# Second-pass products recast as split float32r matmuls in reused SBUF slots, with a reordered, staggered late phase

A Trainium2 kernel in raw Bass, reviewed for correctness before it was run.

## The reference

~~~python
import numpy as np
import jax
import jax.numpy as jnp
def _softmax(x, axis=-1):
    return jax.nn.softmax(x, axis=axis)
def _gelu(x):
    return jax.nn.gelu(x, approximate=True)
def _silu(x):
    return jax.nn.silu(x)
def _sigmoid(x):
    return jax.nn.sigmoid(x)
def _layernorm(x, axis=-1, eps=1e-05):
    m = jnp.mean(x, axis=axis, keepdims=True)
    v = jnp.var(x, axis=axis, keepdims=True)
    return (x - m) / jnp.sqrt(v + eps)
def _scatter_add(tgt, idx, src, axis=0):
    return tgt.at[idx].add(src)
def _segment_sum(src, seg, n):
    return jax.ops.segment_sum(src, seg, n)
kernel_name = 'mk_adj_preln_d1_adj_r2_9e448b'
def setup_inputs(seed: int=0):
    np.random.seed(seed)
    _w = jnp.asarray
    def _rec_inputs():
        import jax
        import jax.numpy as jnp
        _gk = jax.random.key(seed)
        x = -0.000929 + 1 * jax.random.normal(jax.random.fold_in(_gk, 1), (8192, 128), jnp.float32)
        _a = jax.random.bernoulli(jax.random.fold_in(_gk, 2), 0.000244141, (8192, 8192))
        _a = jnp.logical_or(_a, jnp.eye(8192, dtype=bool))
        _af = _a.astype(jnp.float32)
        _af = _af * jax.random.uniform(jax.random.fold_in(_gk, 3), (8192, 8192), jnp.float32, 0.05, 1)
        adj = _af
        return (x, adj)
    x, adj = _rec_inputs()
    def _L0_gnn_setup():
        import jax, jax.numpy as jnp
        import numpy as np
        N, IN_DIM, OUT_DIM = (4096, 128, 128)
        key = jax.random.key(seed)
        k1, k2, k3, k4 = jax.random.split(key, 4)
        X = jax.random.normal(k1, (N, IN_DIM), dtype=jnp.float32)
        A = jax.random.uniform(k2, (N, N), dtype=jnp.float32)
        bound = 1.0 / np.sqrt(IN_DIM)
        W = jax.random.uniform(k3, (OUT_DIM, IN_DIM), minval=-bound, maxval=bound, dtype=jnp.float32)
        b = jax.random.uniform(k4, (OUT_DIM,), minval=-bound, maxval=bound, dtype=jnp.float32)
        return {'X': X, 'A': A, 'W': W, 'b': b}
    _L0_gnn_all = _L0_gnn_setup()
    _L0_gnn_in = {k: v for k, v in _L0_gnn_all.items() if k in ('W', 'b')}
    del _L0_gnn_all
    return {'x': x, 'adj': adj, 'L0_gnn_W': _L0_gnn_in['W'], 'L0_gnn_b': _L0_gnn_in['b']}
def reference(x, adj, L0_gnn_W, L0_gnn_b):
    import jax
    import jax.numpy as jnp
    def _L0_gnn_ref(X, A, W, b):
        import jax, jax.numpy as jnp
        import numpy as np
        N, IN_DIM, OUT_DIM = (4096, 128, 128)
        n = A.shape[0]
        A_hat = A + jnp.eye(n, dtype=A.dtype)
        d_inv_sqrt = A_hat.sum(axis=1) ** (-0.5)
        A_norm = d_inv_sqrt[:, None] * A_hat * d_inv_sqrt[None, :]
        H = A_norm @ X
        return H @ W.T + b
    h = jnp.maximum(_layernorm(x, axis=-1), 0.0)
    x = x + _L0_gnn_ref(h, adj, L0_gnn_W, L0_gnn_b)
    return x
_drawn_inputs = setup_inputs
def setup_inputs(seed=0):
    import zlib
    import numpy as np
    out = dict(_drawn_inputs(seed))
    spreads = {}
    factors = {}
    for name, (base, spread) in spreads.items():
        noise = np.random.default_rng([zlib.crc32(name.encode()), seed]).standard_normal(out[name].shape)
        drawn = base * np.exp(spread * noise) if base else spread * noise
        out[name] = jnp.asarray(drawn.astype(out[name].dtype))
    for name, factor in factors.items():
        out[name] = (out[name] * factor).astype(out[name].dtype)
    return out
~~~

## The kernel before

This version passed the check below.

~~~python
import concourse.bass as bass
from concourse import mybir
from concourse.alu_op_type import AluOpType as ALU
from contextlib import ExitStack
P = 128
D = 128
TILES = 4
STRIP = TILES * P
BAND = 3
SLOTS = 14
BANKS = 6
LAG = 2
EPS = 1e-5
def plan(n_strips):
    loads, steps, number = [], [], {}
    def load(i, j, again):
        number[i, j, again] = len(loads)
        loads.append((i, j, again))
    def product(i, j, again):
        group = i + n_strips * again
        first = (j == i + BAND + 1) if again else (j == 0)
        last = j == n_strips - 1 or (not again and j == i + BAND)
        steps.append(("product", number[i, j, again], group, first, last))
    for s in range(n_strips):
        for j in list(range(s + BAND + 1, n_strips)) + list(range(s, min(s + BAND + 1, n_strips))) + list(range(s)):
            load(s, j, False)
        for j in range(s):
            if j == max(s - LAG, 0):
                steps.append(("row sums", s))
            product(s, j, False)
        if s == 0:
            steps.append(("row sums", s))
        for i in range(max(s - BAND, 0), s + 1):
            product(i, s, False)
    tail = [("output", e) for e in range(BAND + 1)]
    for i in range(n_strips - BAND - 1):
        for j in range(i + BAND + 1, n_strips):
            load(i, j, True)
            product(i, j, True)
            if tail:
                steps.append(tail.pop(0))
        tail.append(("output", BAND + 1 + i))
    steps += tail
    LOAD_US, SUM_US, PRODUCT_US = 2.6, 2.4, 3.5
    used = {step[1] for step in steps if step[0] == "product"}
    landed, freed, holder, slots, before = {}, {}, [None] * SLOTS, [], []
    at, clock = 0, 0.0
    for n, (i, j, again) in enumerate(loads):
        slot = min(range(SLOTS), key=lambda k: -1 if holder[k] is None else freed.get(holder[k], 1e9))
        old = holder[slot]
        assert old is None or old in freed
        slots.append(slot)
        before.append(old)
        holder[slot] = n
        start = max(landed.get(n - 1, 0.0), freed.get(old, 0.0))
        landed[n] = start + LOAD_US
        if n not in used:
            freed[n] = landed[n] + SUM_US
        while at < len(steps):
            kind, what = steps[at][:2]
            if kind == "product":
                if what not in landed:
                    break
                clock = max(clock, landed[what]) + PRODUCT_US
                freed[what] = clock
            elif kind == "row sums":
                if (what + 1) * n_strips - 1 not in landed:
                    break
                clock = max(clock, landed[(what + 1) * n_strips - 1] + 2 * SUM_US)
            at += 1
    return loads, steps, slots, before
def preln_gcn_kernel(nc, x, adj, wT, b, out):
    F32 = mybir.dt.float32
    ACT = mybir.ActivationFunctionType
    NS = x.shape[0] // STRIP
    FIRST_PASS = NS * NS
    RETAKEN = NS - BAND - 1
    loads, steps, slot_of, held_before = plan(NS)
    x_v = x.rearrange("(s p a) d -> s p (a d)", p=P, a=TILES)
    out_v = out.rearrange("(s p a) d -> s p (a d)", p=P, a=TILES)
    sum_step = {}
    for s in range(NS):
        for k in range(NS):
            sum_step[s * NS + k] = s * (NS - 1) + max(k, 1)
    product_step = {}
    for step in steps:
        if step[0] == "product":
            product_step[step[1]] = len(product_step) + 1
    fill = []
    for n, k in enumerate(slot_of):
        fill.append(1 + slot_of[:n].count(k))
    group_end = {}
    for step in steps:
        if step[0] == "product" and step[4]:
            group_end[step[2]] = product_step[step[1]]
    with ExitStack() as ctx:
        def sb(name, shape):
            return ctx.enter_context(nc.sbuf_tensor(name, shape, F32))
        def sem(name):
            return ctx.enter_context(nc.semaphore(name))
        block_sb = sb("block_sb", [P, SLOTS, TILES, STRIP])
        g_sb = sb("g_sb", [P, NS, TILES, D])
        part_sb = sb("part_sb", [P, RETAKEN, STRIP])
        acc_sb = sb("acc_sb", [P, TILES * STRIP])
        half_sb = sb("half_sb", [P, 2 * STRIP])
        fold_sb = sb("fold_sb", [P, 2, STRIP])
        ht_sb = sb("ht_sb", [P, 2, STRIP])
        y_sb = sb("y_sb", [P, 2, TILES, D])
        xres_sb = sb("xres_sb", [P, 2, TILES, D])
        scratch_sb = sb("scratch_sb", [P, D])
        wT_sb = sb("wT_sb", [P, D])
        bias_sb = sb("bias_sb", [P, D])
        ident_sb = sb("ident_sb", [P, P])
        ones_sb = sb("ones_sb", [P, 1])
        power_sb = sb("power_sb", [P, TILES])
        sum_sb = sb("sum_sb", [P, NS, TILES])
        negmean_sb = sb("negmean_sb", [P, NS, TILES])
        square_sb = sb("square_sb", [P, NS, TILES])
        var_sb = sb("var_sb", [P, NS, TILES])
        rstd_sb = sb("rstd_sb", [P, NS, TILES])
        shift_sb = sb("shift_sb", [P, NS, TILES])
        rows_sb = sb("rows_sb", [P, NS, TILES])
        dinv_sb = sb("dinv_sb", [P, NS, TILES])
        h_ps = [ctx.enter_context(nc.psum_tensor(f"h_ps{k}", [P, STRIP], F32)) for k in range(BANKS)]
        rows_ps = ctx.enter_context(nc.psum_tensor("rows_ps", [P, 512], F32))
        y_ps = ctx.enter_context(nc.psum_tensor("y_ps", [P, TILES, D], F32))
        block_loaded = [sem(f"block_loaded{k}") for k in range(SLOTS)]
        x_loaded = [sem(f"x_loaded{s}") for s in range(NS)]
        weights_loaded = sem("weights_loaded")
        bias_loaded = sem("bias_loaded")
        xres_loaded = [sem(f"xres_loaded{k}") for k in range(2)]
        ident_zeroed = sem("ident_zeroed")
        ident_ready = sem("ident_ready")
        ones_ready = sem("ones_ready")
        power_ready = sem("power_ready")
        ln_summed = sem("ln_summed")
        ln_centred = sem("ln_centred")
        ln_squared = sem("ln_squared")
        ln_var = sem("ln_var")
        ln_rstd = sem("ln_rstd")
        ln_scale = sem("ln_scale")
        h_ready = sem("h_ready")
        diagonal_added = sem("diagonal_added")
        sums_done = sem("sums_done")
        halves_done = sem("halves_done")
        folded = sem("folded")
        rows_summed = sem("rows_summed")
        rows_copied = sem("rows_copied")
        dinv_ready = sem("dinv_ready")
        g_ready = sem("g_ready")
        products_done = sem("products_done")
        parts_taken = sem("parts_taken")
        wholes_taken = sem("wholes_taken")
        outputs_done = sem("outputs_done")
        outputs_scaled = sem("outputs_scaled")
        xres_biased = sem("xres_biased")
        residual_added = sem("residual_added")
        stored = [sem(f"stored{k}") for k in range(2)]
        block = ctx.enter_context(nc.Block())
        @block.sync
        def _(sp):
            def load_x(s):
                sp.dma_start(g_sb[:, s].rearrange("p a d -> p (a d)"), x_v[s]).then_inc(x_loaded[s], 16)
            load_x(0)
            for n, (i, j, again) in enumerate(loads):
                old = held_before[n]
                if old is not None:
                    if old < FIRST_PASS:
                        sp.wait_ge(sums_done, sum_step[old])
                    if old in product_step:
                        sp.wait_ge(products_done, product_step[old])
                sp.dma_start(block_sb[:, slot_of[n]], adj[i, j]).then_inc(block_loaded[slot_of[n]], 16)
                if n == 1:
                    sp.dma_start(wT_sb[:], wT).then_inc(weights_loaded, 16)
                if n % 2 == 0 and 1 + n // 2 < NS:
                    load_x(1 + n // 2)
        @block.vector
        def _(dve):
            nc.vector.memset(ones_sb[:], 1.0).then_inc(ones_ready, 1)
            halves_seen = 0
            for s in range(NS):
                for k in range(NS):
                    n = s * NS + k
                    tile = block_sb[:, slot_of[n]]
                    dve.wait_ge(block_loaded[slot_of[n]], 16 * fill[n])
                    if loads[n][0] == loads[n][1]:
                        if s == 0:
                            dve.wait_ge(ident_ready, 1)
                        diagonal = tile.rearrange("p a (c q) -> p (a c) q", q=P)[:, 0:TILES * TILES:TILES + 1]
                        nc.vector.tensor_tensor(diagonal, diagonal, ident_sb[:, None, :].to_broadcast([P, TILES, P]),
                                                ALU.add).then_inc(diagonal_added, 1)
                        dve.wait_ge(diagonal_added, s + 1)
                    flat = tile.rearrange("p a i -> p (a i)")
                    if k == 0:
                        continue
                    if k == 1:
                        before = block_sb[:, slot_of[n - 1]].rearrange("p a i -> p (a i)")
                        if s > 0:
                            dve.wait_ge(halves_done, s)
                    else:
                        before = acc_sb[:]
                        dve.wait_ge(sums_done, sum_step[n] - 1)
                    nc.vector.tensor_tensor(acc_sb[:], before, flat, ALU.add).then_inc(sums_done, 1)
                dve.wait_ge(sums_done, (s + 1) * (NS - 1))
                nc.vector.tensor_tensor(half_sb[:], acc_sb[:, 0:2 * STRIP], acc_sb[:, 2 * STRIP:4 * STRIP],
                                        ALU.add).then_inc(halves_done, 1)
                dve.wait_ge(halves_done, s + 1)
                if s >= 2:
                    dve.wait_ge(rows_summed, s - 1)
                nc.vector.tensor_tensor(fold_sb[:, s % 2], half_sb[:, 0:STRIP], half_sb[:, STRIP:2 * STRIP],
                                        ALU.add).then_inc(folded, 1)
                dve.wait_ge(folded, s + 1)
            for i in range(RETAKEN):
                e = BAND + 1 + i
                dve.wait_ge(products_done, group_end[NS + i])
                dve.wait_ge(parts_taken, i + 1)
                dve.wait_ge(outputs_done, e - 1)
                nc.vector.tensor_tensor(ht_sb[:, e % 2], h_ps[(NS + i) % BANKS][:], part_sb[:, i],
                                        ALU.add).then_inc(wholes_taken, 1)
        @block.tensor
        def _(pe):
            pe.wait_ge(ones_ready, 1)
            for step in steps:
                if step[0] == "row sums":
                    s = step[1]
                    pe.wait_ge(folded, s + 1)
                    if s >= 1:
                        pe.wait_ge(rows_copied, s)
                    for a in range(TILES):
                        last = nc.tensor.matmul(rows_ps[:, a:a + 1], fold_sb[:, s % 2, a * P:(a + 1) * P], ones_sb[:],
                                                start=True, stop=True)
                    last.then_inc(rows_summed, 1)
                elif step[0] == "product":
                    _, n, group, first, last_of_group = step
                    i, j, again = loads[n]
                    pe.wait_ge(block_loaded[slot_of[n]], 16 * fill[n])
                    if i == j:
                        pe.wait_ge(diagonal_added, i + 1)
                    pe.wait_ge(g_ready, j + 1)
                    if first and group >= BANKS:
                        old = group - BANKS
                        if old < NS:
                            pe.wait_ge(parts_taken, old + 1)
                        else:
                            pe.wait_ge(wholes_taken, old - NS + 1)
                    for a in range(TILES):
                        mm = nc.tensor.matmul(h_ps[group % BANKS][:], g_sb[:, j, a], block_sb[:, slot_of[n], a],
                                              start=first and a == 0, stop=last_of_group and a == TILES - 1)
                    mm.then_inc(products_done, 1)
                else:
                    e = step[1]
                    if e == 0:
                        pe.wait_ge(weights_loaded, 16)
                    if e <= BAND:
                        pe.wait_ge(parts_taken, RETAKEN + e + 1)
                    else:
                        pe.wait_ge(wholes_taken, e - BAND)
                    if e >= 1:
                        pe.wait_ge(outputs_scaled, e)
                    for a in range(TILES):
                        mm = nc.tensor.matmul(y_ps[:, a], ht_sb[:, e % 2, a * P:(a + 1) * P], wT_sb[:],
                                              start=True, stop=True)
                    mm.then_inc(outputs_done, 1)
        strip_of_output = list(range(RETAKEN, NS)) + list(range(RETAKEN))
        @block.scalar
        def _(act):
            def layernorm_relu(s):
                act.wait_ge(x_loaded[s], 16)
                for a in range(TILES):
                    if s + a > 0:
                        act.wait_ge(ln_summed, s * TILES + a)
                    nc.scalar.activation(scratch_sb[:], g_sb[:, s, a], ACT.Copy,
                                         accum_out=sum_sb[:, s, a:a + 1]).then_inc(ln_summed, 1)
                act.wait_ge(ln_summed, (s + 1) * TILES)
                act.wait_ge(ln_centred, s + 1)
                for a in range(TILES):
                    if s + a > 0:
                        act.wait_ge(ln_squared, s * TILES + a)
                    nc.scalar.activation(scratch_sb[:], g_sb[:, s, a], ACT.Square, bias=negmean_sb[:, s, a:a + 1],
                                         accum_out=square_sb[:, s, a:a + 1]).then_inc(ln_squared, 1)
                act.wait_ge(ln_squared, (s + 1) * TILES)
                act.wait_ge(ln_scale, s + 1)
                for a in range(TILES):
                    nc.scalar.activation(g_sb[:, s, a], g_sb[:, s, a], ACT.Relu, bias=shift_sb[:, s, a:a + 1],
                                         scale=rstd_sb[:, s, a:a + 1]).then_inc(h_ready, 1)
            def take_part(group):
                act.wait_ge(products_done, group_end[group])
                if group < RETAKEN:
                    dst = part_sb[:, group]
                else:
                    e = group - RETAKEN
                    if e >= 2:
                        act.wait_ge(outputs_done, e - 1)
                    dst = ht_sb[:, e % 2]
                nc.scalar.activation(dst, h_ps[group % BANKS][:], ACT.Copy).then_inc(parts_taken, 1)
            def scale_output(e):
                act.wait_ge(outputs_done, e + 1)
                if e >= 2:
                    act.wait_ge(stored[e % 2], 16 * (e // 2))
                for a in range(TILES):
                    ins = nc.scalar.activation(y_sb[:, e % 2, a], y_ps[:, a], ACT.Copy,
                                               scale=dinv_sb[:, strip_of_output[e], a:a + 1])
                ins.then_inc(outputs_scaled, 1)
            layernorm_relu(0)
            for s in range(NS):
                if s + 1 < NS:
                    layernorm_relu(s + 1)
                act.wait_ge(rows_summed, s + 1)
                nc.scalar.activation(rows_sb[:, s], rows_ps[:, 0:TILES], ACT.Copy).then_inc(rows_copied, 1)
                act.wait_ge(dinv_ready, s + 1)
                act.wait_ge(h_ready, (s + 1) * TILES)
                for a in range(TILES):
                    ins = nc.scalar.activation(g_sb[:, s, a], g_sb[:, s, a], ACT.Copy, scale=dinv_sb[:, s, a:a + 1])
                ins.then_inc(g_ready, 1)
                if s >= BAND:
                    take_part(s - BAND)
            for e in range(NS):
                if RETAKEN + e + 1 < NS:
                    take_part(RETAKEN + e + 1)
                scale_output(e)
        @block.gpsimd
        def _(pool):
            nc.gpsimd.memset(ident_sb[:], 0.0).then_inc(ident_zeroed, 1)
            nc.gpsimd.memset(power_sb[:], -0.5).then_inc(power_ready, 1)
            pool.wait_ge(ident_zeroed, 1)
            nc.gpsimd.affine_select(out=ident_sb[:], in_=ident_sb[:], compare_op=ALU.not_equal, fill=1.0, base=0,
                                    pattern=[[-1, P]], channel_multiplier=1).then_inc(ident_ready, 1)
            pool.dma_start(bias_sb[:], b[0:1, :].to_broadcast([P, D])).then_inc(bias_loaded, 16)
            pool.wait_ge(power_ready, 1)
            def layernorm_scale(s):
                pool.wait_ge(ln_summed, (s + 1) * TILES)
                nc.gpsimd.tensor_scalar(negmean_sb[:, s], sum_sb[:, s], -1.0 / D, None, ALU.mult).then_inc(ln_centred, 1)
                pool.wait_ge(ln_squared, (s + 1) * TILES)
                nc.gpsimd.tensor_scalar(var_sb[:, s], square_sb[:, s], 1.0 / D, EPS, ALU.mult, ALU.add).then_inc(ln_var, 1)
                pool.wait_ge(ln_var, s + 1)
                nc.gpsimd.tensor_tensor(rstd_sb[:, s], var_sb[:, s], power_sb[:], ALU.pow).then_inc(ln_rstd, 1)
                pool.wait_ge(ln_rstd, s + 1)
                pool.wait_ge(ln_centred, s + 1)
                nc.gpsimd.tensor_tensor(shift_sb[:, s], negmean_sb[:, s], rstd_sb[:, s], ALU.mult).then_inc(ln_scale, 1)
            layernorm_scale(0)
            for s in range(NS):
                if s + 1 < NS:
                    layernorm_scale(s + 1)
                pool.wait_ge(rows_copied, s + 1)
                nc.gpsimd.tensor_tensor(dinv_sb[:, s], rows_sb[:, s], power_sb[:], ALU.pow).then_inc(dinv_ready, 1)
            def load_residual(e):
                pool.dma_start(xres_sb[:, e % 2].rearrange("p a d -> p (a d)"), x_v[strip_of_output[e]])\
                    .then_inc(xres_loaded[e % 2], 16)
            pool.wait_ge(bias_loaded, 16)
            load_residual(0)
            for e in range(NS):
                if e >= 1:
                    pool.wait_ge(residual_added, e)
                if e + 1 < NS:
                    load_residual(e + 1)
                pool.wait_ge(xres_loaded[e % 2], 16 * (e // 2 + 1))
                nc.gpsimd.tensor_tensor(xres_sb[:, e % 2], xres_sb[:, e % 2],
                                        bias_sb[:, None, :].to_broadcast([P, TILES, D]), ALU.add)\
                    .then_inc(xres_biased, 1)
                pool.wait_ge(xres_biased, e + 1)
                pool.wait_ge(outputs_scaled, e + 1)
                nc.gpsimd.tensor_tensor(y_sb[:, e % 2], y_sb[:, e % 2], xres_sb[:, e % 2], ALU.add)\
                    .then_inc(residual_added, 1)
                pool.wait_ge(residual_added, e + 1)
                pool.dma_start(out_v[strip_of_output[e]], y_sb[:, e % 2].rearrange("p a d -> p (a d)"))\
                    .then_inc(stored[e % 2], 16)
            for k in range(2):
                pool.wait_ge(stored[k], 16 * (NS // 2))
def kernel(x, adj, L0_gnn_W, L0_gnn_b):
    import numpy as np
    import concourse.bacc as bacc
    from concourse.bass_utils import run_bass_kernel_spmd
    n = x.shape[0]
    s = n // STRIP
    blocks = np.asarray(adj).reshape(s, P, TILES, s, P, TILES).transpose(0, 3, 4, 5, 2, 1)
    arrays = {
        "x": np.ascontiguousarray(x),
        "adj": np.ascontiguousarray(blocks).reshape(s, s, P, TILES, STRIP),
        "wT": np.ascontiguousarray(np.asarray(L0_gnn_W).T),
        "b": np.ascontiguousarray(L0_gnn_b).reshape(1, D),
    }
    nc = bacc.Bacc("TRN2", target_bir_lowering=False, num_devices=1)
    args = [nc.dram_tensor(k, v.shape, mybir.dt.from_np(v.dtype), kind="ExternalInput").ap() for k, v in arrays.items()]
    out = nc.dram_tensor("out", (n, D), mybir.dt.float32, kind="ExternalOutput").ap()
    preln_gcn_kernel(nc, *args, out)
    r = run_bass_kernel_spmd(nc, [arrays], core_ids=[0])
    return r.results[0]["out"]
~~~

## The change

After its first four blocks, the second pass over the off-band adjacency blocks replaces each fp32 product with three float32r products. Each operand is split into a rounded high part (ScalarE copy) and a remainder (VectorE subtract), so the fp32-level result comes from cheaper matmuls. The split operands live in block slots 5 to 13, which the second pass no longer loads into. The retaken strips run in a new order, and `late_steps` staggers the evacuation, projection and scaling of finished strips differently on VectorE, TensorE and ScalarE so that the engines overlap.

~~~diff
--- before.py
+++ after.py
@@ -1,4 +1,5 @@
+import numpy as np
 import concourse.bass as bass
 from concourse import mybir
 from concourse.alu_op_type import AluOpType as ALU
 from contextlib import ExitStack
@@ -8,17 +9,23 @@
 STRIP = TILES * P
 BAND = 3
 SLOTS = 14
 BANKS = 6
-LAG = 2
+LAG = 1
 EPS = 1e-5
+LATE_SLOTS = 5
+WHOLE = 4
+HALF = TILES // 2
+SPLITS = 3
+DVE_LATER, PE_LATER, ACT_LATER = 1, 2, 4
 def plan(n_strips):
     loads, steps, number = [], [], {}
+    order = list(range(4, n_strips - BAND - 1)) + [3, 2, 1, 0]
     def load(i, j, again):
         number[i, j, again] = len(loads)
         loads.append((i, j, again))
     def product(i, j, again):
-        group = i + n_strips * again
+        group = n_strips + order.index(i) if again else i
         first = (j == i + BAND + 1) if again else (j == 0)
         last = j == n_strips - 1 or (not again and j == i + BAND)
         steps.append(("product", number[i, j, again], group, first, last))
     for s in range(n_strips):
@@ -31,23 +38,18 @@
         if s == 0:
             steps.append(("row sums", s))
         for i in range(max(s - BAND, 0), s + 1):
             product(i, s, False)
-    tail = [("output", e) for e in range(BAND + 1)]
-    for i in range(n_strips - BAND - 1):
+    for i in order:
         for j in range(i + BAND + 1, n_strips):
             load(i, j, True)
             product(i, j, True)
-            if tail:
-                steps.append(tail.pop(0))
-        tail.append(("output", BAND + 1 + i))
-    steps += tail
-    LOAD_US, SUM_US, PRODUCT_US = 2.6, 2.4, 3.5
+    LOAD_US, SUM_US, PRODUCT_US = 2.9, 2.4, 3.5
     used = {step[1] for step in steps if step[0] == "product"}
     landed, freed, holder, slots, before = {}, {}, [None] * SLOTS, [], []
     at, clock = 0, 0.0
     for n, (i, j, again) in enumerate(loads):
-        slot = min(range(SLOTS), key=lambda k: -1 if holder[k] is None else freed.get(holder[k], 1e9))
+        slot = min(range(LATE_SLOTS if again else SLOTS), key=lambda k: -1 if holder[k] is None else freed.get(holder[k], 1e9))
         old = holder[slot]
         assert old is None or old in freed
         slots.append(slot)
         before.append(old)
@@ -67,16 +69,16 @@
                 if (what + 1) * n_strips - 1 not in landed:
                     break
                 clock = max(clock, landed[(what + 1) * n_strips - 1] + 2 * SUM_US)
             at += 1
-    return loads, steps, slots, before
+    return loads, steps, slots, before, order
 def preln_gcn_kernel(nc, x, adj, wT, b, out):
     F32 = mybir.dt.float32
     ACT = mybir.ActivationFunctionType
     NS = x.shape[0] // STRIP
     FIRST_PASS = NS * NS
     RETAKEN = NS - BAND - 1
-    loads, steps, slot_of, held_before = plan(NS)
+    loads, steps, slot_of, held_before, order = plan(NS)
     x_v = x.rearrange("(s p a) d -> s p (a d)", p=P, a=TILES)
     out_v = out.rearrange("(s p a) d -> s p (a d)", p=P, a=TILES)
     sum_step = {}
     for s in range(NS):
@@ -88,17 +90,36 @@
             product_step[step[1]] = len(product_step) + 1
     fill = []
     for n, k in enumerate(slot_of):
         fill.append(1 + slot_of[:n].count(k))
+    again_products = [step for step in steps if step[0] == "product" and loads[step[1]][2]]
+    early_end = len(product_step) - len(again_products)
+    split_half = {}
+    for step in again_products[WHOLE:]:
+        split_half[step[1]] = 2 * (len(split_half) + 1)
+    g_order = []
+    for step in again_products[WHOLE:]:
+        if loads[step[1]][1] not in g_order:
+            g_order.append(loads[step[1]][1])
+    def late_steps(later):
+        due, made = [[k, e] for k, e in zip(range(BAND + 1), range(BAND + 1))], []
+        for at, step in enumerate(again_products):
+            made.append(("block", step))
+            made += [("strip", e) for when, e in due if when == at]
+            due = [d for d in due if d[0] != at]
+            if step[4]:
+                due.append([at + later, BAND + 1 + step[2] - NS])
+        return made + [("strip", e) for _, e in due]
     group_end = {}
     for step in steps:
         if step[0] == "product" and step[4]:
-            group_end[step[2]] = product_step[step[1]]
+            group_end[step[2]] = split_half.get(step[1], product_step[step[1]])
     with ExitStack() as ctx:
         def sb(name, shape):
             return ctx.enter_context(nc.sbuf_tensor(name, shape, F32))
         def sem(name):
             return ctx.enter_context(nc.semaphore(name))
+        block_at = -(-nc.sbuf_base // 32) * 32
         block_sb = sb("block_sb", [P, SLOTS, TILES, STRIP])
         g_sb = sb("g_sb", [P, NS, TILES, D])
         part_sb = sb("part_sb", [P, RETAKEN, STRIP])
         acc_sb = sb("acc_sb", [P, TILES * STRIP])
@@ -120,8 +141,21 @@
         rstd_sb = sb("rstd_sb", [P, NS, TILES])
         shift_sb = sb("shift_sb", [P, NS, TILES])
         rows_sb = sb("rows_sb", [P, NS, TILES])
         dinv_sb = sb("dinv_sb", [P, NS, TILES])
+        F32R = mybir.dt.float32r
+        slot_bytes = TILES * STRIP * 4
+        space = [block_at + LATE_SLOTS * slot_bytes]
+        def reuse(name, shape):
+            at = space[0]
+            space[0] += 4 * int(np.prod(shape[1:]))
+            assert space[0] <= block_at + SLOTS * slot_bytes
+            return nc.alloc_sbuf_tensor_at(name, shape, F32R, offset=at)
+        LATE_J = NS - BAND - 1
+        ghi_sb = reuse("ghi_sb", [P, LATE_J, TILES, D])
+        glo_sb = reuse("glo_sb", [P, LATE_J, TILES, D])
+        ahi_sb = reuse("ahi_sb", [P, SPLITS, HALF, STRIP])
+        alo_sb = reuse("alo_sb", [P, SPLITS, HALF, STRIP])
         h_ps = [ctx.enter_context(nc.psum_tensor(f"h_ps{k}", [P, STRIP], F32)) for k in range(BANKS)]
         rows_ps = ctx.enter_context(nc.psum_tensor("rows_ps", [P, 512], F32))
         y_ps = ctx.enter_context(nc.psum_tensor("y_ps", [P, TILES, D], F32))
         block_loaded = [sem(f"block_loaded{k}") for k in range(SLOTS)]
@@ -148,8 +182,13 @@
         rows_copied = sem("rows_copied")
         dinv_ready = sem("dinv_ready")
         g_ready = sem("g_ready")
         products_done = sem("products_done")
+        ghi_ready = sem("ghi_ready")
+        glo_ready = sem("glo_ready")
+        ahi_ready = sem("ahi_ready")
+        alo_ready = sem("alo_ready")
+        halves_multiplied = sem("halves_multiplied")
         parts_taken = sem("parts_taken")
         wholes_taken = sem("wholes_taken")
         outputs_done = sem("outputs_done")
         outputs_scaled = sem("outputs_scaled")
@@ -166,9 +205,11 @@
                 old = held_before[n]
                 if old is not None:
                     if old < FIRST_PASS:
                         sp.wait_ge(sums_done, sum_step[old])
-                    if old in product_step:
+                    if old in split_half:
+                        sp.wait_ge(alo_ready, split_half[old])
+                    elif old in product_step:
                         sp.wait_ge(products_done, product_step[old])
                 sp.dma_start(block_sb[:, slot_of[n]], adj[i, j]).then_inc(block_loaded[slot_of[n]], 16)
                 if n == 1:
                     sp.dma_start(wT_sb[:], wT).then_inc(weights_loaded, 16)
@@ -176,9 +217,8 @@
                     load_x(1 + n // 2)
         @block.vector
         def _(dve):
             nc.vector.memset(ones_sb[:], 1.0).then_inc(ones_ready, 1)
-            halves_seen = 0
             for s in range(NS):
                 for k in range(NS):
                     n = s * NS + k
                     tile = block_sb[:, slot_of[n]]
@@ -209,60 +249,101 @@
                     dve.wait_ge(rows_summed, s - 1)
                 nc.vector.tensor_tensor(fold_sb[:, s % 2], half_sb[:, 0:STRIP], half_sb[:, STRIP:2 * STRIP],
                                         ALU.add).then_inc(folded, 1)
                 dve.wait_ge(folded, s + 1)
-            for i in range(RETAKEN):
-                e = BAND + 1 + i
-                dve.wait_ge(products_done, group_end[NS + i])
-                dve.wait_ge(parts_taken, i + 1)
-                dve.wait_ge(outputs_done, e - 1)
-                nc.vector.tensor_tensor(ht_sb[:, e % 2], h_ps[(NS + i) % BANKS][:], part_sb[:, i],
-                                        ALU.add).then_inc(wholes_taken, 1)
+            split_j = 0
+            for kind, what in late_steps(DVE_LATER):
+                if kind == "block":
+                    n, j = what[1], loads[what[1]][1]
+                    if n not in split_half:
+                        continue
+                    if j in g_order[split_j:split_j + 1]:
+                        split_j += 1
+                        dve.wait_ge(ghi_ready, split_j)
+                        dve.wait_ge(products_done, early_end)
+                        nc.vector.tensor_tensor(glo_sb[:, j - BAND - 1], g_sb[:, j], ghi_sb[:, j - BAND - 1],
+                                                ALU.subtract).then_inc(glo_ready, 1)
+                    for half in range(2):
+                        k = split_half[n] - 2 + half
+                        dve.wait_ge(ahi_ready, k + 1)
+                        if k >= SPLITS:
+                            dve.wait_ge(halves_multiplied, k - SPLITS + 1)
+                        nc.vector.tensor_tensor(alo_sb[:, k % SPLITS],
+                                                block_sb[:, slot_of[n], half * HALF:(half + 1) * HALF],
+                                                ahi_sb[:, k % SPLITS], ALU.subtract).then_inc(alo_ready, 1)
+                elif what > BAND:
+                    e, group = what, NS + what - BAND - 1
+                    dve.wait_ge(halves_multiplied, group_end[group])
+                    dve.wait_ge(parts_taken, order[e - BAND - 1] + 1)
+                    dve.wait_ge(outputs_done, e - 1)
+                    nc.vector.tensor_tensor(ht_sb[:, e % 2], h_ps[group % BANKS][:], part_sb[:, order[e - BAND - 1]],
+                                            ALU.add).then_inc(wholes_taken, 1)
         @block.tensor
         def _(pe):
             pe.wait_ge(ones_ready, 1)
+            def row_sums(s):
+                pe.wait_ge(folded, s + 1)
+                if s >= 1:
+                    pe.wait_ge(rows_copied, s)
+                for a in range(TILES):
+                    last = nc.tensor.matmul(rows_ps[:, a:a + 1], fold_sb[:, s % 2, a * P:(a + 1) * P], ones_sb[:],
+                                            start=True, stop=True)
+                last.then_inc(rows_summed, 1)
+            def product(n, group, first, last_of_group):
+                i, j, again = loads[n]
+                if n not in split_half:
+                    pe.wait_ge(block_loaded[slot_of[n]], 16 * fill[n])
+                if i == j:
+                    pe.wait_ge(diagonal_added, i + 1)
+                pe.wait_ge(g_ready, j + 1)
+                if first and group >= BANKS:
+                    old = group - BANKS
+                    if old < NS:
+                        pe.wait_ge(parts_taken, old + 1)
+                    else:
+                        pe.wait_ge(wholes_taken, old - NS + 1)
+                bank = h_ps[group % BANKS]
+                for a in range(TILES):
+                    start, stop = first and a == 0, last_of_group and a == TILES - 1
+                    if n not in split_half:
+                        mm = nc.tensor.matmul(bank[:], g_sb[:, j, a], block_sb[:, slot_of[n], a], start=start, stop=stop)
+                        continue
+                    k, jj = split_half[n] - 2 + a // HALF, j - BAND - 1
+                    pe.wait_ge(glo_ready, g_order.index(j) + 1)
+                    pe.wait_ge(ahi_ready, k + 1)
+                    ahi, alo = ahi_sb[:, k % SPLITS, a % HALF], alo_sb[:, k % SPLITS, a % HALF]
+                    nc.tensor.matmul(bank[:], ghi_sb[:, jj, a], ahi, start=start, stop=False)
+                    nc.tensor.matmul(bank[:], glo_sb[:, jj, a], ahi, start=False, stop=False)
+                    pe.wait_ge(alo_ready, k + 1)
+                    mm = nc.tensor.matmul(bank[:], ghi_sb[:, jj, a], alo, start=False, stop=stop)
+                    if a % HALF == HALF - 1:
+                        mm.then_inc(halves_multiplied, 1)
+                if n not in split_half:
+                    mm.then_inc(products_done, 1)
+            def output(e):
+                if e == 0:
+                    pe.wait_ge(weights_loaded, 16)
+                if e <= BAND:
+                    pe.wait_ge(parts_taken, RETAKEN + e + 1)
+                else:
+                    pe.wait_ge(wholes_taken, e - BAND)
+                if e >= 1:
+                    pe.wait_ge(outputs_scaled, e)
+                for a in range(TILES):
+                    mm = nc.tensor.matmul(y_ps[:, a], ht_sb[:, e % 2, a * P:(a + 1) * P], wT_sb[:],
+                                          start=True, stop=True)
+                mm.then_inc(outputs_done, 1)
             for step in steps:
                 if step[0] == "row sums":
-                    s = step[1]
-                    pe.wait_ge(folded, s + 1)
-                    if s >= 1:
-                        pe.wait_ge(rows_copied, s)
-                    for a in range(TILES):
-                        last = nc.tensor.matmul(rows_ps[:, a:a + 1], fold_sb[:, s % 2, a * P:(a + 1) * P], ones_sb[:],
-                                                start=True, stop=True)
-                    last.then_inc(rows_summed, 1)
-                elif step[0] == "product":
-                    _, n, group, first, last_of_group = step
-                    i, j, again = loads[n]
-                    pe.wait_ge(block_loaded[slot_of[n]], 16 * fill[n])
-                    if i == j:
-                        pe.wait_ge(diagonal_added, i + 1)
-                    pe.wait_ge(g_ready, j + 1)
-                    if first and group >= BANKS:
-                        old = group - BANKS
-                        if old < NS:
-                            pe.wait_ge(parts_taken, old + 1)
-                        else:
-                            pe.wait_ge(wholes_taken, old - NS + 1)
-                    for a in range(TILES):
-                        mm = nc.tensor.matmul(h_ps[group % BANKS][:], g_sb[:, j, a], block_sb[:, slot_of[n], a],
-                                              start=first and a == 0, stop=last_of_group and a == TILES - 1)
-                    mm.then_inc(products_done, 1)
+                    row_sums(step[1])
+                elif not loads[step[1]][2]:
+                    product(*step[1:])
+            for kind, what in late_steps(PE_LATER):
+                if kind == "block":
+                    product(*what[1:])
                 else:
-                    e = step[1]
-                    if e == 0:
-                        pe.wait_ge(weights_loaded, 16)
-                    if e <= BAND:
-                        pe.wait_ge(parts_taken, RETAKEN + e + 1)
-                    else:
-                        pe.wait_ge(wholes_taken, e - BAND)
-                    if e >= 1:
-                        pe.wait_ge(outputs_scaled, e)
-                    for a in range(TILES):
-                        mm = nc.tensor.matmul(y_ps[:, a], ht_sb[:, e % 2, a * P:(a + 1) * P], wT_sb[:],
-                                              start=True, stop=True)
-                    mm.then_inc(outputs_done, 1)
-        strip_of_output = list(range(RETAKEN, NS)) + list(range(RETAKEN))
+                    output(what)
+        strip_of_output = list(range(RETAKEN, NS)) + order
         @block.scalar
         def _(act):
             def layernorm_relu(s):
                 act.wait_ge(x_loaded[s], 16)
@@ -313,12 +394,34 @@
                     ins = nc.scalar.activation(g_sb[:, s, a], g_sb[:, s, a], ACT.Copy, scale=dinv_sb[:, s, a:a + 1])
                 ins.then_inc(g_ready, 1)
                 if s >= BAND:
                     take_part(s - BAND)
-            for e in range(NS):
-                if RETAKEN + e + 1 < NS:
-                    take_part(RETAKEN + e + 1)
-                scale_output(e)
+            take_part(RETAKEN + 1)
+            split_j = 0
+            for kind, what in late_steps(ACT_LATER):
+                if kind == "block":
+                    n, j = what[1], loads[what[1]][1]
+                    if n not in split_half:
+                        continue
+                    if split_half[n] == 2:
+                        act.wait_ge(products_done, early_end)
+                        act.wait_ge(sums_done, NS * (NS - 1))
+                    if j in g_order[split_j:split_j + 1]:
+                        split_j += 1
+                        act.wait_ge(g_ready, j + 1)
+                        nc.scalar.activation(ghi_sb[:, j - BAND - 1], g_sb[:, j], ACT.Copy).then_inc(ghi_ready, 1)
+                    act.wait_ge(block_loaded[slot_of[n]], 16 * fill[n])
+                    for half in range(2):
+                        k = split_half[n] - 2 + half
+                        if k >= SPLITS:
+                            act.wait_ge(halves_multiplied, k - SPLITS + 1)
+                            act.wait_ge(alo_ready, k - SPLITS + 1)
+                        nc.scalar.activation(ahi_sb[:, k % SPLITS], block_sb[:, slot_of[n], half * HALF:(half + 1) * HALF],
+                                             ACT.Copy).then_inc(ahi_ready, 1)
+                else:
+                    scale_output(what)
+                    if RETAKEN + what + 2 < NS:
+                        take_part(RETAKEN + what + 2)
         @block.gpsimd
         def _(pool):
             nc.gpsimd.memset(ident_sb[:], 0.0).then_inc(ident_zeroed, 1)
             nc.gpsimd.memset(power_sb[:], -0.5).then_inc(power_ready, 1)
~~~

## The check

The check is the build for the chip, then a run in the instruction-level simulator with its race detector on. The run must end, and the outputs must be finite and agree with the reference within bounds. The ways it can end:

A. it passes
B. a data race: two accesses to the same memory (SBUF, PSUM or DRAM) that nothing orders, a PSUM bank conflict among them
C. a semaphore race: a wait that different increments can meet, or an increment or clear that is not ordered with a wait and can change what the wait sees
D. deadlock or hang: instructions wait on each other for ever, whether the build finds the cycle, the simulator stops, or the run times out
E. NaN or inf turns up in an output or on the way
F. wrong values: finite, but they differ from the reference by more than the check allows
G. a read of memory that was never written or still holds another tile's data, or an access out of bounds
H. the build refuses the kernel: no space, an operand or instruction that the hardware rules do not allow, or a check of the builder such as low-precision accumulation
I. the chip stops the program with an error

## The review, before the run

With 8192 rows, NS=16 and RETAKEN=12. There are 256 first loads and 78 second loads. First-pass products number `early_end`=178, and 74 of the 78 later ones are split.

**Reused memory.** A slot is 8192 B per partition, so slots 5 to 13 give 73728 B. `ghi_sb` and `glo_sb` take 24576 B each, `ahi_sb` and `alo_sb` 12288 B each: exactly 73728, so the assert holds. Second loads use `range(LATE_SLOTS ...)`, slots 0 to 4 only.

ScalarE's first write there follows `act.wait_ge(products_done, early_end)` and `act.wait_ge(sums_done, NS * (NS - 1))`, which is 240. Every first load is summed, so this covers DMA writes, VectorE accesses and TensorE reads. VectorE waits for `ghi_ready` and `early_end` before its first `glo_sb` write, and its first `alo_sb` write follows that.

The least trusted place is `block_at = -(-nc.sbuf_base // 32) * 32`. It assumes the allocator's current base and 32-byte alignment. If it were low, `ghi_sb` would overlap the end of slot 4. Nothing shown contradicts it.

**Halves ring.** Half k uses entry k%3. ScalarE waits for `halves_multiplied` and `alo_ready` at k-2, so TensorE and VectorE are finished with half k-3. VectorE waits for `halves_multiplied` at k-2 before overwriting `alo_sb`. TensorE waits for `glo_ready`, `ahi_ready` and `alo_ready`. Each split product increments `halves_multiplied` twice, matching `split_half`=2, 4, ..., 148.

**Block slots.** SP waits for `alo_ready` at `split_half[old]`; both halves have then been read by VectorE, and by ScalarE before it. Whole products still release through `products_done`. VectorE's block read is ordered through ScalarE's `block_loaded` wait and `ahi_ready`.

**g order.** `g_order` is [12,13,14,15,9,10,11,7,8,6,5,4]: 12 entries, with j-4 in 0 to 11. Both walkers advance at each first appearance, so the counts agree.

**PSUM.** Six h banks plus rows and y make eight. Groups 16 to 21 wait for `parts_taken` 11 to 16; groups 22 to 27 wait for `wholes_taken` 1 to 6. Each group owns its bank, and `start` is set only on its first matmul. That matches the Trainium skill's "PSUM — Partial Sum Buffer", where `first_mm` clears bits over the whole bank.

**Deadlock.** Groups end at late indices 7, 14, 20, 25, 29, 32, 34, 35, 44, 54, 65, 77. VectorE handles a strip one block later, TensorE two, ScalarE four. Having finished block P, TensorE lets ScalarE complete block P+1.

- TensorE's output e needs `outputs_scaled` e, so it needs end(e-1)+4 ≤ end(e)+3. The tightest case is e=11: scaling of output 10 sits after ScalarE block 38, and TensorE stalls after block 37. Block 38's second half is k=69 and needs 67 halves; 68 exist. VectorE needs only the first half of block 37. It clears with nothing spare.
- VectorE's strip 11 needs `outputs_done` 10, and output 9 comes after TensorE block 34.
- Outputs 0 to 3 alternate with scaling and `take_part` 14 and 15, all satisfied in order.

**First pass.** `LAG` 1 puts row sums before product (s, s-1). At that point ten band blocks plus that one are held, 11 of 14 slots. The k=1 load would stall only if it took the k=0 slot; products spaced 3.5 against 5.3 for a summed load prevent that.

**Output mapping.** `ht_sb` combines group NS+e-4 with `part_sb[:, order[e-4]]`, and `strip_of_output` uses the same `order`. `ht_sb` reuse waits for `outputs_done` e-1.

**Numerics and types.** Producers of all four operands write float32r, so any rounding happens at the producer. Only lo×lo is dropped. Off-band blocks are sparse, so the residual is small. Matmul width is 512 fp32, one bank.

**Residual doubt.** The remaining risk is the placement call, mixed fp32/float32r operands in `tensor_tensor`, and group 16 accumulating fp32 and then float32r.

Chances: A 0.79, B 0.05, C 0.01, D 0.04, E 0.01, F 0.03, G 0.02, H 0.05, I 0.00.

Forecast: A

## The result

The version passed the check.

## Which parts matter

Each of these was run through the same check:

- the change without its part at lines 213 to 320 (from `for i in range(RETAKEN):`) of the kernel before: deadlocked ("DeadlockException: Deadlock detected! / simulate(): machine quiescent with 11 timeline(s) still parked — deadlock: /   core 0 I-1764: parked on SemWait { wait: SyncWait { sync_type: semaphore, id: 161, ant_name: Some("outputs_done"), wait_mode: sem_ge_imm, wait_value: Some(3), wait_reg: None }, receive_overhead_ns: 7 }")

## Why

The check passed, so the orders below are enough in the simulator. The ablation supports only part of this; the rest is read from the code.

**Reused slots.** The four `reuse` tensors fill block slots 5 to 13 exactly: 24576 + 24576 + 12288 + 12288 = 73728 bytes, or nine slots of 8192. Second loads choose from `range(LATE_SLOTS if again else SLOTS)`, so no late DMA writes there.

ScalarE's first write follows `act.wait_ge(products_done, early_end)` (178) and `act.wait_ge(sums_done, NS * (NS - 1))` (240). VectorE's first `glo_sb` write follows `ghi_ready` and `products_done`. On ScalarE the `early_end` wait repeats an order already there: `take_part(15)` comes before the first split block and waits for `group_end[15]`, which is also 178. Without any such order, ScalarE could overwrite a block TensorE was still reading (not run).

**Halves ring.** Half k uses entry k % 3. ScalarE waits for `halves_multiplied` and `alo_ready` at k - 2, so half k - 3 has been multiplied and subtracted. VectorE waits for `halves_multiplied` at the same count. SP may reload a split block's slot at `alo_ready` because TensorE never reads the raw block of a split product. A split product increments `halves_multiplied` twice, which matches `split_half` in steps of two.

**Late stagger.** This is the tightest place found. Retaken groups end at late blocks 7, 14, 20, 25, 29, 32, 34, 35, 44, 54, 65 and 77.

- In TensorE's order, output 11 follows block 37 and waits for `outputs_scaled` 11.
- In ScalarE's order, the scaling of output 10 follows block 38. Its last half is k = 69, which needs 67 halves multiplied and 67 `alo_ready`.
- TensorE has multiplied 68 halves by then. VectorE's half 66, the 67th, is the first half of block 37. That block comes after strip 11, which waits for 64 halves multiplied (through block 35), `parts_taken` 12 and `outputs_done` 10, and output 9 follows TensorE's block 34.

So ScalarE reaches the scaling and the cycle never closes. With `ACT_LATER` at 5, the scaling would follow block 39. Half 71 would need 69 halves while TensorE was parked with 68 done: a deadlock (not run).

**Banks and numbers.** `start` is set only on a group's first matmul, and the later ones accumulate. Groups 16 to 21 wait for `parts_taken` 11 to 16, and groups 22 to 27 for `wholes_taken` 1 to 6. Strip order is carried by one list, `order`, used for group numbers, for `part_sb[:, order[e - BAND - 1]]` and for `strip_of_output`. Using the old natural order for `part_sb` alone would add another strip's part, and for `strip_of_output` alone would scale and store a strip as another (not run).

**The run with a part left out.** It restores the old late loops on VectorE, TensorE and ScalarE while keeping the new `plan`.

- The waiter: in VectorE's old loop, the first trip has e = 4, so `dve.wait_ge(outputs_done, e - 1)` waits for 3. The earlier waits in that trip are met: `group_end[16]` is now 8, and `parts_taken` need only reach 1. This matches the printed `wait_value: Some(3)`.
- The missing holder: old TensorE code increments `outputs_done` only in its `else` branch, for `("output", e)` steps. The new `plan` creates none, so nothing ever increments it. The old loops do not increment `alo_ready` either, which SP's new wait needs.

This shows that the planner and the engine loops must change together. It does not test any single wait in the new loops.

**Not settled.** No run varies the late offsets, `LATE_SLOTS` or `SPLITS`. How far float32r rounds in the simulator is not shown either; a pass only shows that the three-term sum is accurate enough. The computed `block_at` is confirmed only through the pass.

## On a chip

The rounding of float32r by the ScalarE and VectorE writes and by the matmuls is not stated in anything shown, so the accuracy of the hi/lo split on silicon is open. The semaphore waits are fixed at build time, but the planner's time constants choose the slots, and with them which earlier load each reload waits for; other constants give other waits, which would have to be checked again. A speed gain is not shown by a simulator pass.

## The review in hindsight

The forecast of A was right. The deciding step was the deadlock count: the review listed the group ends, found that consecutive ends 34 and 35 are the tight pair, and checked half 69 against the halves TensorE had finished. Its exact fill of slots 5 to 13 and the two waits ahead of ScalarE's first write covered the main race, though `take_part(15)` already gives the `early_end` order.

One phrase is loose. "It clears with nothing spare" follows its own figures of 67 needed and 68 present, so one half is spare; what is not spare is a whole block.

The `LAG` paragraph is the weakest. It argues from planner spacing ("3.5 against 5.3") that the k=1 load does not take the k=0 slot, without counting out the slot choices. The pass closes that for 16 strips.

The residual doubts about mixed fp32 and float32r operands and about group 16 were reasonable, because no line shown settles them.

## What to carry to other kernels

When engines walk one schedule with different delays, write each engine's order side by side and test the closest pair of events against the ring depth between them, in real counts. When a planner stops emitting a kind of step, every engine loop that consumed or waited on it must change too: the run with the old loops stopped on a semaphore whose only increment had lost its steps. When dead slots are reused at fixed offsets, check the bytes exactly and find the wait that covers every earlier reader and writer before the first new write.
